# A change to a kernel

A Trainium2 kernel in Tile for eight cores. Each change is traced through the code before it is run; then its result is given, and at the end why.

## The inputs

From the reference program:

~~~python
kernel_name = 'mk_prb_d1_jaxref_r4_fc8c6e'
_drawn_inputs = setup_float32
def setup_float32(seed: int=0):
    np.random.seed(seed)
    _w = jnp.asarray
    def _L0_attn_setup():
        import jax, jax.numpy as jnp
        import numpy as np
        H = 16
        D_IN = 512
        D_H = D_IN // H
        key = jax.random.key(0)
        k1, k2, k3 = jax.random.split(key, 3)
        b, L = (2, 512)
        x = jax.random.normal(k1, (b, L, D_IN), dtype=jnp.float32)
        W_qkv = jax.random.normal(k2, (3 * D_IN, D_IN), dtype=jnp.float32) * D_IN ** (-0.5)
        W_o = jax.random.normal(k3, (D_IN, D_IN), dtype=jnp.float32) * D_IN ** (-0.5)
        return {'x': x, 'W_qkv': W_qkv, 'W_o': W_o}
    _L0_attn_in = _L0_attn_setup()
    def _L0_ffn_setup():
        import jax, jax.numpy as jnp
        import numpy as np
        EPS = 1e-06
        Q_B = 128.0
        def layer_norm(x):
            mean = jnp.mean(x, axis=-1, keepdims=True)
            var = jnp.var(x, axis=-1, keepdims=True)
            return (x - mean) / jnp.sqrt(var + EPS)
        def absmax_quant(x):
            gamma = jnp.max(jnp.abs(x), axis=-1, keepdims=True)
            x_hat = jnp.clip(x * Q_B / gamma, -Q_B + EPS, Q_B - EPS)
            return x_hat * gamma / Q_B
        def ternarize_weights(w):
            gamma = jnp.mean(jnp.abs(w))
            return jnp.sign(jnp.round(w / (gamma + EPS))) * gamma
        def bitlinear(x, w):
            xn = layer_norm(x)
            x_hat = xn + jax.lax.stop_gradient(absmax_quant(xn) - xn)
            w_hat = w + jax.lax.stop_gradient(ternarize_weights(w) - w)
            return jnp.einsum('bsd,od->bso', x_hat, w_hat)
        key = jax.random.key(0)
        k1, k2, k3 = jax.random.split(key, 3)
        B, S, D = (4, 512, 512)
        x = jax.random.normal(k1, (B, S, D), dtype=jnp.float32)
        w_fc = jax.random.normal(k2, (4 * D, D), dtype=jnp.float32) / np.sqrt(D)
        w_proj = jax.random.normal(k3, (D, 4 * D), dtype=jnp.float32) / np.sqrt(4 * D)
        return {'x': x, 'w_fc': w_fc, 'w_proj': w_proj}
    _L0_ffn_in = _L0_ffn_setup()
    _d = {'L0_attn_x': _L0_attn_in['x'], 'L0_attn_W_qkv': _L0_attn_in['W_qkv'], 'L0_attn_W_o': _L0_attn_in['W_o'], 'L0_ffn_w_fc': _L0_ffn_in['w_fc'], 'L0_ffn_w_proj': _L0_ffn_in['w_proj']}
    _x0 = _d['L0_attn_x']
    _d['L0_attn_x'] = jax.random.normal(jax.random.fold_in(jax.random.key(0), 1), (8, 1024, 512), dtype=_x0.dtype)
    del _x0
    return _d
def setup_float32(seed=0):
    import zlib
    import numpy as np
    out = dict(_drawn_inputs(seed))
    spreads = {}
    factors = {}
    for name, (base, spread) in spreads.items():
        noise = np.random.default_rng([zlib.crc32(name.encode()), seed]).standard_normal(out[name].shape)
        drawn = base * np.exp(spread * noise) if base else spread * noise
        out[name] = jnp.asarray(drawn.astype(out[name].dtype))
    for name, factor in factors.items():
        out[name] = (out[name] * factor).astype(out[name].dtype)
    return out
def setup_inputs():
    return {k: jnp.asarray(v).astype(jnp.bfloat16) for k, v in setup_float32(0).items()}
~~~

## The kernel

This version passes the check below.

~~~python
from contextlib import ExitStack
from concourse import bass, mybir
from concourse.libnrt import get_dma_mask_from_physical
from concourse.masks import make_identity
from concourse.replica_groups import CoreAddress, logical_to_physical_core_id
F32, BF16 = mybir.dt.float32, mybir.dt.bfloat16
AF, ALU, AX = mybir.ActivationFunctionType, mybir.AluOpType, mybir.AxisListType
ET = mybir.EngineType
ALL8 = [list(range(8))]
CORES = ("core_a", "core_b", "hbm")
def input_shard_spec():
    return {
        "L0_attn_x": (CORES, None, None),
        "L0_ffn_w_fc": (CORES, None),
        "L0_ffn_w_proj": (None, CORES),
    }
def route(arm, src, dst):
    base = arm.logical - arm.logical % 8
    s = logical_to_physical_core_id(base + src, arm.node_id_4)
    d = logical_to_physical_core_id(base + dst, arm.node_id_4)
    a = CoreAddress.from_physical(d)
    return a.pnc, a.rid, get_dma_mask_from_physical(s, d)
def kernel(tc, ins, outs):
    nc = tc.nc
    x, wqkv, wo = ins["L0_attn_x"], ins["L0_attn_W_qkv"], ins["L0_attn_W_o"]
    wfc, wproj, out = ins["L0_ffn_w_fc"], ins["L0_ffn_w_proj"], outs[0]
    S32 = 32 ** -0.5
    with (
        ExitStack() as stack,
        tc.sbuf_pool(name="per", bufs=1) as per,
        tc.sbuf_pool(name="ov", bufs=1) as ov,
        tc.sbuf_pool(name="wk", bufs=2) as wk,
        tc.psum_pool(name="ps", bufs=3) as ps,
        tc.psum_pool(name="pm", bufs=1) as pm,
        tc.tile_pool(name="dr", bufs=1, space=bass.MemoryType.DRAM) as dr,
        tc.manual_schedule(engines={ET.PE, ET.Activation, ET.DVE, ET.Pool, ET.SP}),
    ):
        x_sb = per.tile([128, 2, 4, 512], BF16, name="x_sb")
        xnT = per.tile([128, 4, 1024], BF16, name="xnT")
        s2b = per.tile([128, 1024], F32, name="s2b")
        woT = per.tile([128, 4, 512], BF16, name="woT")
        wfcA = per.tile([128, 8, 1024], BF16, name="wfcA")
        wpA = per.tile([128, 8, 1024], BF16, name="wpA")
        KT = per.tile([128, 12 * 342], BF16, name="KT")
        V33 = per.tile([128, 32, 4, 33], BF16, name="V33")
        O = per.tile([128, 8, 512], BF16, name="O")
        ident = per.tile([128, 128], BF16, name="ident")
        ones_b = per.tile([128, 128], BF16, name="ones_b")
        ones_f = per.tile([128, 128], F32, name="ones_f")
        mv = per.tile([128, 8, 2], F32, name="mv")
        r1 = per.tile([128, 8], F32, name="r1")
        nmr1 = per.tile([128, 8], F32, name="nmr1")
        s2 = per.tile([128, 8], F32, name="s2")
        s2p = per.tile([128, 2, 8], BF16, name="s2p")
        tmp8 = per.tile([128, 8], F32, name="tmp8")
        part = per.tile([128, 2], F32, name="part")
        partA = per.tile([128, 8, 2], F32, name="partA")
        psm = per.tile([128, 2], F32, name="psm")
        ngam = per.tile([128, 2], F32, name="ngam")
        thr = per.tile([128, 2], F32, name="thr")
        nthr = per.tile([128, 2], F32, name="nthr")
        eps5 = per.tile([128, 1], F32, name="eps5")
        m2 = per.tile([128, 4, 2], F32, name="m2")
        bq = per.tile([128, 4], F32, name="bq")
        negC = per.tile([128, 4], F32, name="negC")
        blk = per.tile([128, 4], BF16, name="blk")
        eps6 = per.tile([128, 1], F32, name="eps6")
        Rb = per.tile([128, 512], F32, name="Rb")
        off = [0]
        def early(shape, name, at=None):
            n = 2
            for s in shape[1:]:
                n *= s
            if at is not None:
                return ov.tile(shape, BF16, name=name, offset=at)
            t = ov.tile(shape, BF16, name=name, offset=off[0])
            off[0] += (n + 31) // 32 * 32
            return t
        wraw = early([128, 12, 512], "wraw")
        wT = early([128, 4, 1536], "wT")
        QN = early([128, 12 * 342], "QN")
        woraw = early([128, 4, 512], "woraw")
        wfraw = early([128, 2, 512], "wfraw")
        wpraw = early([128, 4, 256], "wpraw")
        wfT = early([128, 4, 256], "wfT")
        wpT = early([128, 2, 512], "wpT")
        wfq = early([128, 1024], "wfq", 8192)
        wpq = early([128, 1024], "wpq", 10240)
        Vc = early([128, 32, 128], "Vc", 0)
        sqs = early([128, 2, 1024], "sq")
        dg = early([128, 2, 8, 128], "dg")
        vsb2 = [early([114, 1536], f"vsb{i}") for i in range(2)]
        xr = x[0].rearrange("(jh p a) d -> jh p a d", jh=2, a=4)
        wr = wqkv.rearrange("(et p) d -> p et d", p=128)
        nc.sync.dma_start(out=x_sb[:, 0, 0:2], in_=xr[0, :, 0:2])
        nc.scalar.dma_start(out=x_sb[:, 0, 2:4], in_=xr[0, :, 2:4])
        nc.sync.dma_start(out=wraw[:, 0:4], in_=wr[:, 0:4])
        nc.scalar.dma_start(out=wraw[:, 4:8], in_=wr[:, 4:8])
        nc.sync.dma_start(out=wraw[:, 8:12], in_=wr[:, 8:12])
        nc.sync.dma_start(out=x_sb[:, 1], in_=xr[1])
        nc.sync.dma_start(out=wfraw[:], in_=wfc.rearrange("(k p) d -> p k d", p=128))
        nc.sync.dma_start(out=wpraw[:], in_=wproj.rearrange("(k p) f -> p k f", p=128))
        nc.sync.dma_start(out=woraw[:], in_=wo.rearrange("(k p) d -> p k d", p=128))
        nc.scalar.preload_act_table_set("natural_log_exp_and_others")
        make_identity(nc, ident[:])
        nc.vector.memset(ones_b[:], 1.0)
        nc.vector.memset(ones_f[:], 1.0)
        nc.vector.memset(eps5[:], 1e-5)
        nc.vector.memset(blk[:], 0.0)
        for b in range(4):
            nc.vector.memset(blk[32 * b : 32 * b + 32, b : b + 1], 1.0)
        nc.vector.memset(eps6[:], 1e-6)
        nc.vector.memset(V33[:, :, :, 32:33], 1.0)
        early_ps = [True]
        mi_n, hold = [0], [False]
        def mi(shape, dt, name):
            if early_ps[0]:
                return ps.tile(shape, dt, name=name, tag="s")
            mi_n[0] += 1
            tag = "mb" if hold[0] or mi_n[0] % 2 else "ma"
            return pm.tile(shape, dt, name=name, tag=tag, bufs=1)
        def mm(o, l, r, st, sp):
            nc.tensor.matmul(o, lhsT=l, rhs=r, start=st, stop=sp)
        def copy(eng, o, i):
            if eng is nc.scalar:
                nc.scalar.activation(o, i, AF.Copy)
            else:
                eng.tensor_copy(o, i)
        xn_tiles = {}
        def ln_half(jh, eng):
            c = slice(4 * jh, 4 * jh + 4)
            for a in range(4):
                st = wk.tile([128, 6], F32, name="bst")
                nc.vector.bn_stats(st[:], x_sb[:, jh, a])
                nc.vector.bn_aggr(mv[:, 4 * jh + a], st[:])
            v = mv[:, c, 1]
            nc.scalar.activation(tmp8[:, c], v, AF.Ln, bias=eps5[:])
            nc.scalar.activation(r1[:, c], tmp8[:, c], AF.Exp, scale=-0.5)
            nc.vector.scalar_tensor_tensor(nmr1[:, c], mv[:, c, 0], -1.0, r1[:, c], ALU.mult, ALU.mult)
            for a in range(4):
                t = 4 * jh + a
                xn = wk.tile([128, 512], BF16, name="xn", bufs=4)
                eng.tensor_scalar(xn[:], x_sb[:, jh, a], r1[:, t : t + 1], nmr1[:, t : t + 1], ALU.mult, ALU.add)
                xn_tiles[jh, a] = xn
        def ln2():
            nc.vector.tensor_tensor(s2[:], r1[:], r1[:], ALU.mult)
            nc.vector.tensor_tensor(s2[:], s2[:], mv[:, :, 1], ALU.mult)
            nc.scalar.activation(s2[:], s2[:], AF.Ln, bias=eps6[:])
            nc.scalar.activation(s2[:], s2[:], AF.Exp, scale=-0.5)
            nc.vector.tensor_copy(s2p[:, 0], s2[:])
            nc.vector.tensor_tensor(s2p[:, 1], s2[:], s2p[:, 0], ALU.subtract)
            for i in range(2):
                for jh in range(2):
                    c = slice(4 * jh, 4 * jh + 4)
                    nc.vector.tensor_tensor(dg[:, i, c], ident[:].unsqueeze(1).to_broadcast([128, 4, 128]),
                                            s2p[:, i, c].unsqueeze(2).to_broadcast([128, 4, 128]), ALU.mult)
        def s2bc(jh):
            p = mi([128, 4, 128], F32, "pmb")
            for i in range(2):
                mm(p[:], ones_b[:], dg[:, i, 4 * jh : 4 * jh + 4], i == 0, i == 1)
            nc.vector.tensor_copy(s2b[:].rearrange("q (jh p a) -> q jh a p", jh=2, a=4)[:, jh], p[:])
        def xT(jh, a0, dst, engs, pool=None):
            p = mi([128, 2, 4, 128], BF16, "pmt")
            for i in range(2):
                for dc in range(4):
                    nc.tensor.transpose(p[:, i, dc], xn_tiles[jh, a0 + i][:, dc * 128 : dc * 128 + 128], ident[:])
            d = dst[:].rearrange("q dc (jh p a) -> q jh a dc p", jh=2, a=4)
            for i in range(2):
                copy(engs[i], d[:, jh, a0 + i], p[:, i])
        def wtrans(et0, eng):
            p = mi([128, 2, 4, 128], BF16, "pmw")
            for i in range(2):
                for dc in range(4):
                    nc.tensor.transpose(p[:, i, dc], wraw[:, et0 + i, dc * 128 : dc * 128 + 128], ident[:])
            copy(eng, wT[:].rearrange("q dc (et e) -> q et dc e", e=128)[:, et0 : et0 + 2], p[:])
        bounds = [0, 86, 171, 257, 342]
        qk_eng = [0]
        def qkproj(ch, et0, engs):
            t0, t1 = bounds[ch], bounds[ch + 1]
            n = t1 - t0
            p = mi([128, 2, 2, 86], F32, "pmq")
            for qk in range(2):
                for e in range(2):
                    for dc in range(4):
                        b = 341 * qk
                        mm(p[:, qk, e, :n], wT[:, dc, (et0 + e) * 128 : (et0 + e) * 128 + 128],
                           xnT[:, dc, b + t0 : b + t1], dc == 0, dc == 3)
            for qk, dst in ((0, QN), (1, KT)):
                d = dst[:].rearrange("q (t e) -> q e t", e=12)[:, et0 : et0 + 2, t0:t1]
                copy(engs[qk], d, p[:, qk, :, :n])
        def norms(ch):
            sq = sqs
            nm = wk.tile([128, 2], F32, name="nm", bufs=1)
            dq = wk.tile([128, 2, 128], BF16, name="dq", bufs=1)
            def n1():
                q, k = QN[:, 1024 * ch : 1024 * ch + 1024], KT[:, 4 + 1024 * ch : 1028 + 1024 * ch]
                nc.vector.tensor_tensor(sq[:, 0], q, q, ALU.mult)
                nc.vector.tensor_tensor(sq[:, 1], k, k, ALU.mult)
            def n2():
                p = mi([128, 2, 8, 4], F32, "pmn")
                for i in range(2):
                    for t in range(8):
                        mm(p[:, i, t], sq[:, i, 128 * t : 128 * t + 128], blk[:], True, True)
                nc.vector.tensor_reduce(nm[:], p[:].rearrange("p i t b -> p i (t b)"), AX.X, ALU.max)
                for i in range(2):
                    nc.vector.tensor_scalar(dq[:, i], ident[:], nm[:, i : i + 1], None, ALU.mult)
            def n3():
                p = mi([128, 2, 128], F32, "pmd")
                mm(p[:], ones_b[:], dq[:], True, True)
                nc.vector.tensor_reduce(m2[:, ch], p[:], AX.X, ALU.max)
                e = bq[:, ch : ch + 1]
                nc.vector.tensor_scalar(e, m2[:, ch, 0:1], m2[:, ch, 1:2], 1e-30, ALU.mult, ALU.add)
                nc.scalar.activation(e, e, AF.Ln)
                nc.scalar.activation(e, e, AF.Exp, scale=0.5)
                nc.vector.tensor_scalar(e, e, -1.02 * S32, 70.0, ALU.mult, ALU.add)
                nc.vector.tensor_scalar(negC[:, ch : ch + 1], e, 0.0, None, ALU.min)
                ready.add(ch)
            return n1, n2, n3
        ready = set()
        qd = {}
        QR = {}
        def qstore(ch):
            t = dr.tile([128, 1024], BF16, name=f"qd{ch}")
            nc.sync.dma_start(out=t[:], in_=QN[:, 1024 * ch : 1024 * ch + 1024])
            qd[ch] = t
        def qload(ch, qc):
            t = per.tile([128, 2, 1024], BF16, name="QR", bufs=4)
            src = qd[ch][:].rearrange("(a d) j -> d a j", a=4)
            for rg in range(4):
                nc.sync.dma_start(out=t[32 * rg : 32 * rg + 32], in_=src[:, 2 * qc : 2 * qc + 2])
            QR[ch, qc] = t
        vd = dr.tile([342, 1536], BF16, name="vd")
        vsbs = {}
        def vproj(vt, ec):
            if ec == 0:
                vsbs[vt] = vsb2[vt % 2]
            p = mi([114, 512], F32, "pmv")
            tk = 682 + 114 * vt
            for dc in range(4):
                mm(p[:], xnT[:, dc, tk : tk + 114], wT[:, dc, ec * 512 : ec * 512 + 512], dc == 0, dc == 3)
            nc.vector.tensor_copy(vsbs[vt][:, ec * 512 : ec * 512 + 512], p[:])
            if ec == 2:
                nc.sync.dma_start(out=vd[114 * vt : 114 * vt + 114], in_=vsbs[vt][:])
                h0, h1 = ((0, 10), (10, 20), (20, 32))[vt]
                vf = vd[:].flatten()[1024 : 1024 + 16384 * 32].rearrange("(hh p e) -> p hh e", p=128, e=128)
                nc.sync.dma_start(out=Vc[:, h0:h1], in_=vf[:, h0:h1])
                nc.gpsimd.tensor_copy(V33[:, h0:h1, :, 0:32], Vc[:, h0:h1].rearrange("q h (b d) -> q h b d", b=4))
        Pt = {}
        def step(segs):
            P = per.tile([128, 4, 512], BF16, name="P", bufs=6)
            w = 512 // len(segs)
            h0 = segs[0][1]
            for pair in range(2):
                s = ps.tile([128, 2, 512], F32, name="s", tag="s")
                for n, (c, h, half) in enumerate(segs):
                    q = QR[h // 4, min(c, 1)]
                    jq = 256 * (h % 4) + (128 if c == 3 else 0)
                    j = 4 + 256 * h + 128 * half
                    for i in range(2):
                        b = 2 * pair + i
                        sl = slice(32 * b, 32 * b + 32)
                        rhs = q[sl, :, jq : jq + 256] if c == 0 else q[sl, (0, 0, 1, 1)[c], jq : jq + w]
                        mm(s[:, i, n * w : n * w + w], KT[sl, j : j + 128], rhs, True, True)
                nc.scalar.activation(P[:, 2 * pair : 2 * pair + 2], s[:], AF.Exp, scale=S32, bias=negC[:, h0 // 4 : h0 // 4 + 1])
            for n, (c, h, half) in enumerate(segs):
                Pt[c, h, half] = (P, n * w, w)
        tiles_of = {0: (0, 1, 2, 3), 1: (4, 5), 2: (6,), 3: (7,)}
        def pv(c, hs):
            ts = tiles_of[c]
            p = mi([128, 4, 33], F32, "pmo")
            n = 0
            for h in hs:
                for i in range(len(ts)):
                    for half in range(2):
                        P, o, w = Pt[c, h, half]
                        for b in range(4):
                            mm(p[:, n], P[:, b, o + 128 * i : o + 128 * i + 128], V33[:, 2 * h + half, b],
                               half == 0 and b == 0, half == 1 and b == 3)
                    n += 1
            rl = wk.tile([128, 4, 1], F32, name="rl")
            nc.vector.reciprocal(rl[:, :n], p[:, :n, 32:33])
            if len(hs) == 1:
                o, q, l = O[:, ts[0] : ts[0] + n, 32 * hs[0] : 32 * hs[0] + 32], p[:, :n, 0:32], rl[:, :n]
            else:
                o = O[:, ts[0], 32 * hs[0] : 32 * hs[0] + 32 * n].rearrange("q (h d) -> q h d", h=n)
                q, l = p[:, :n, 0:32], rl[:, :n]
            nc.vector.tensor_tensor(o, q, l.to_broadcast([128, n, 32]), ALU.mult)
        hT = None
        def ffn1(ft, t2):
            r, k = ft // 2, ft % 2
            p = mi([128, 512], F32, "pmf")
            for dc in range(4):
                mm(p[:], wfcA[:, r, dc * 256 + 128 * k : dc * 256 + 128 * k + 128], xnT[:, dc, 512 * t2 : 512 * t2 + 512], dc == 0, dc == 3)
            nc.vector.tensor_tensor(hT[:, ft, 512 * t2 : 512 * t2 + 512], p[:], s2b[:, 512 * t2 : 512 * t2 + 512], ALU.mult)
        AA, VV = (nc.scalar, nc.scalar), (nc.vector, nc.vector)
        ln_half(0, nc.vector)
        for i in range(4):
            wtrans(2 * i, nc.scalar)
        xT(0, 0, xnT, VV)
        xT(0, 2, xnT, VV)
        for i in range(4, 6):
            wtrans(2 * i, nc.scalar)
        for i in range(3):
            qkproj(0, 2 * i, AA)
        ln_half(1, nc.vector)
        for i in range(3, 6):
            qkproj(0, 2 * i, AA)
        qstore(0)
        qload(0, 0)
        n1, n2, n3 = norms(0)
        n1()
        for i in range(3):
            qkproj(1, 2 * i, AA)
        xT(1, 0, xnT, AA)
        n2()
        for i in range(3, 6):
            qkproj(1, 2 * i, AA)
        xT(1, 2, xnT, AA)
        n3()
        qstore(1)
        qload(1, 0)
        for ec in range(3):
            vproj(0, ec)
        nc.vector.tensor_reduce(part[:, 0:1], wfraw[:], AX.XY, ALU.add, apply_absolute_value=True)
        nc.vector.tensor_reduce(part[:, 1:2], wpraw[:], AX.XY, ALU.add, apply_absolute_value=True)
        def g_exchange():
            with tc.collective(replica_groups=ALL8, shared_outs=[partA[:]], sems=1) as cc:
                (rv,) = cc.sems
                inc = cc.remote_dma_broadcast_einops(partA[:], part[:], remote_sem=rv, repeat="R p f -> S p R f")
                cc.wait_inc(rv, inc, acquire=[partA[:]])
        g_exchange()
        def fc_trans():
            p = mi([128, 4, 2, 128], BF16, "pmx")
            for k in range(2):
                for dc in range(4):
                    nc.tensor.transpose(p[:, dc, k], wfraw[:, k, dc * 128 : dc * 128 + 128], ident[:])
            nc.vector.tensor_copy(wfT[:].rearrange("q dc (k f) -> q dc k f", k=2), p[:])
            p = mi([128, 2, 4, 128], BF16, "pmy")
            for k in range(2):
                for oc in range(4):
                    nc.tensor.transpose(p[:, k, oc], wpraw[:, oc, k * 128 : k * 128 + 128], ident[:])
            nc.vector.tensor_copy(wpT[:].rearrange("q k (oc o) -> q k oc o", oc=4), p[:])
        def gamma():
            nc.vector.tensor_reduce(psm[:], partA[:].rearrange("p r f -> p f r"), AX.X, ALU.add)
            p = mi([128, 2], F32, "pmg")
            mm(p[:], ones_f[:], psm[:], True, True)
            nc.vector.tensor_scalar(ngam[:], p[:], -(2.0 ** -20), None, ALU.mult)
            nc.vector.tensor_scalar(thr[:], ngam[:], -0.5, 0.5e-6, ALU.mult, ALU.add)
            nc.vector.tensor_scalar(nthr[:], thr[:], -1.0, None, ALU.mult)
        def ternary(i):
            raw, q, dst = ((wfT, wfq, wfcA), (wpT, wpq, wpA))[i]
            flat = raw[:].rearrange("q a b -> q (a b)")
            pos = wk.tile([128, 1024], BF16, name="pos", bufs=1)
            nc.vector.tensor_scalar(pos[:], flat, thr[:, i : i + 1], None, ALU.is_gt)
            nc.vector.scalar_tensor_tensor(q[:], flat, nthr[:, i : i + 1], pos[:], ALU.is_lt, ALU.subtract)
            with tc.collective(replica_groups=ALL8, shared_outs=[dst[:]], sems=1) as cc:
                (rv,) = cc.sems
                inc = cc.remote_dma_broadcast_einops(dst[:], q[:], remote_sem=rv, repeat="R p f -> S p R f")
                cc.wait_inc(rv, inc, acquire=[dst[:]])
        def wo_trans():
            for k0 in range(0, 4, 2):
                p = mi([128, 2, 4, 128], BF16, "pmz")
                for i in range(2):
                    for dc in range(4):
                        nc.tensor.transpose(p[:, i, dc], woraw[:, k0 + i, dc * 128 : dc * 128 + 128], ident[:])
                nc.vector.tensor_copy(woT[:].rearrange("q dc (k e) -> q k dc e", k=4)[:, k0 : k0 + 2], p[:])
        early_ps[0] = False
        fills = []
        F = lambda c, f: fills.append((c, f))
        def norm_items(ch):
            n1, n2, n3 = norms(ch)
            return [(0, n1), (400, n2), (100, n3)]
        def mix(*cols):
            n = max(map(len, cols))
            for i in range(n):
                for c in cols:
                    if i < len(c):
                        F(*c[i])
        QI = lambda ch: [(750, lambda i=i: qkproj(ch, 2 * i, VV)) for i in range(6)]
        VI = lambda vt: [(1050, lambda ec=ec: vproj(vt, ec)) for ec in range(3)]
        SL = lambda ch: [(0, lambda: (qstore(ch), qload(ch, 0)))]
        mix([(900, fc_trans)] + QI(2)[:4], norm_items(1) + [(100, gamma), (0, lambda: ternary(0))])
        mix(QI(2)[4:] + SL(2) + VI(1), [(0, lambda: ternary(1)), (0, ln2)])
        mix(QI(3), norm_items(2) + [(600, lambda: s2bc(0)), (600, lambda: s2bc(1))])
        mix(SL(3) + VI(2), norm_items(3))
        F(900, wo_trans)
        def start_late():
            nonlocal hT
            hT = ov.tile([128, 16, 1024], BF16, name="hT", offset=0)
        F(0, start_late)
        F(0, lambda: late_tiles())
        F(0, lambda: rsum1())
        for t2 in range(2):
            for ft in range(16):
                F(1050, lambda ft=ft, t2=t2: ffn1(ft, t2))
        done = [0.0]
        def run_fill(target):
            while fills and done[0] < target:
                c, f = fills.pop(0)
                done[0] += c
                f()
        stepsA = [[(0, h, half)] for h in range(16) for half in range(2)]
        stepsB = [[(1, h, 0), (1, h, 1)] for h in range(16)]
        for c in (2, 3):
            stepsB += [[(c, h + i, half) for i in range(2) for half in range(2)] for h in range(0, 16, 2)]
        pend = []
        def after(segs):
            hs = [h for c, h, half in segs if half == 1]
            if hs:
                pend.append((segs[0][0], hs))
        gel = [False]
        def gelu():
            gel[0] = True
            for jh in range(2):
                for g in range(4):
                    v = hT[:, 4 * g : 4 * g + 4, 512 * jh : 512 * jh + 512]
                    nc.scalar.activation(v, v, AF.Gelu, scale=ngam[:, 0:1])
            nc.scalar.preload_act_table_set("natural_log_exp_and_others")
        st_sb = per.tile([128, 8, 2], F32, name="st_sb")
        sc = per.tile([128, 8], F32, name="sc")
        nmu = per.tile([128, 8], F32, name="nmu")
        def late_tiles():
            nonlocal t2b, h2s, hs2, ob
            t2b = ov.tile([128, 8, 512], BF16, name="t2b", offset=32768)
            hs2 = ov.tile([128, 8, 512], BF16, name="hs2", offset=40960)
            ob = [ov.tile([128, 512], BF16, name=f"ob{i}", offset=49152 + 1024 * i) for i in range(2)]
            h2s = ov.tile([128, 16, 512], BF16, name="h2", offset=51200)
        t2b = h2s = hs2 = ob = None
        def h_tok(ft, jh, a):
            return hT[:, ft, 512 * jh + a : 512 * jh + 512 : 4]
        def fold(jh, k):
            v = hT[:, :, 512 * jh : 512 * jh + 512]
            A = nc.vector.tensor_tensor
            if k < 8:
                A(h2s[:, 2 * k : 2 * k + 2], v[:, 2 * k : 2 * k + 2], v[:, 2 * k : 2 * k + 2], ALU.mult)
            elif k < 12:
                g = 2 * (k - 8)
                A(h2s[:, g : g + 2], h2s[:, g : g + 2], h2s[:, 8 + g : 10 + g], ALU.add)
                A(hs2[:, g : g + 2], v[:, g : g + 2], v[:, 8 + g : 10 + g], ALU.add)
            else:
                A(h2s[:, 0:4], h2s[:, 0:4], h2s[:, 4:8], ALU.add)
                A(hs2[:, 0:4], hs2[:, 0:4], hs2[:, 4:8], ALU.add)
        def stats(jh):
            p = mi([128, 4, 2], F32, "pms")
            for a in range(4):
                for i, src in enumerate((hs2, h2s)):
                    for g in range(4):
                        mm(p[:, a, i : i + 1], src[:, g, a:512:4], ones_b[:, 0:1], g == 0, g == 3)
            nc.vector.tensor_scalar(st_sb[:, 4 * jh : 4 * jh + 4], p[:], 1.0 / 2048, None, ALU.mult)
        def stats_fin2(jh):
            c = slice(4 * jh, 4 * jh + 4)
            mu, ms = st_sb[:, c, 0], st_sb[:, c, 1]
            t = tmp8[:, c]
            nc.vector.tensor_scalar(nmu[:, c], mu, -1.0, None, ALU.mult)
            nc.vector.tensor_tensor(t, mu, mu, ALU.mult)
            nc.vector.tensor_tensor(t, ms, t, ALU.subtract)
            nc.vector.tensor_scalar(t, t, 0.0, None, ALU.max)
            nc.scalar.activation(t, t, AF.Ln, bias=eps6[:])
            nc.scalar.activation(sc[:, c], t, AF.Exp, scale=-0.5)
            nc.vector.tensor_scalar(sc[:, c], sc[:, c], ngam[:, 1:2], None, ALU.mult)
        def rsum1():
            v = wpA[:].rearrange("q r (k o) -> q (r k) o", k=2)
            w = hs2[:]
            nc.gpsimd.tensor_tensor(w, v[:, 0:8], v[:, 8:16], ALU.add)
            for n in (4, 2, 1):
                nc.gpsimd.tensor_tensor(w[:, 0:n], w[:, 0:n], w[:, n : 2 * n], ALU.add)
        def rsum2():
            p = mi([128, 512], F32, "pmr")
            mm(p[:], ones_b[:], hs2[:, 0], True, True)
            nc.vector.tensor_copy(Rb[:], p[:])
        yp = {}
        ysb = {}
        def ffn2(t, part_, tag="ma"):
            a, jh = t // 2, t % 2
            if part_ == 0:
                yp[t] = pm.tile([128, 512], F32, name="yp", tag=tag, bufs=1)
                hold[0] = True
            p = yp[t]
            for ft in range(4 * part_, 4 * part_ + 4):
                mm(p[:], h_tok(ft, jh, a), wpA[:, ft // 2, (ft % 2) * 512 : (ft % 2) * 512 + 512], ft == 0, ft == 15)
            if part_ == 3:
                hold[0] = False
                c = 4 * jh + a
                u = wk.tile([128, 512], F32, name="u", bufs=4)
                nc.vector.tensor_copy(u[:], p[:])
                yp[t] = u
        def comb(t):
            a, jh = t // 2, t % 2
            c, u = 4 * jh + a, yp[t]
            nc.vector.scalar_tensor_tensor(u[:], Rb[:], nmu[:, c : c + 1], u[:], ALU.mult, ALU.add)
            merge(t, lambda o, base: nc.vector.scalar_tensor_tensor(o, u[:], sc[:, c : c + 1], base, ALU.mult, ALU.add), ("f",))
        parts = {t: set() for t in range(8)}
        def merge(t, add, got):
            a, jh = t // 2, t % 2
            base = t2b[:, t] if parts[t] else x_sb[:, jh, a]
            parts[t].update(got)
            if len(parts[t]) < 5:
                add(t2b[:, t], base)
                return
            o = ob[t % 2]
            add(o[:], base)
            send(t, o)
        oTs = {}
        def otrans(t, d0, d1):
            p = mi([128, 4, 128], BF16, "pmot")
            for dc in range(d0, d1):
                nc.tensor.transpose(p[:, dc], O[:, t, dc * 128 : dc * 128 + 128], ident[:])
            oT = wk.tile([128, 4, 128], BF16, name="oT", bufs=3)
            nc.vector.tensor_copy(oT[:, d0:d1], p[:, d0:d1])
            oTs[t] = oT
        def oproj(t, d0, d1):
            a, jh = t // 2, t % 2
            oT = oTs[t]
            q = mi([128, 512], F32, "pmop")
            for dc in range(d0, d1):
                mm(q[:], oT[:, dc], woT[:, dc], dc == d0, dc == d1 - 1)
            merge(t, lambda o, base: nc.vector.tensor_tensor(o, q[:], base, ALU.add), range(d0, d1))
        def send(t, ob_):
            a, jh = t // 2, t % 2
            rv = col.sems[t]
            for arm in tc.SwitchCoreId([ET.Pool, ET.SP], n=128):
                me = arm.logical % 8
                pnc, rid, mask = route(arm, me, 0)
                col.remote_dma(gd[t, me], ob_[:], remote_sem=rv, pid=pnc, routing_id=rid, dma_engine_mask=mask)
                if me == 0:
                    n = sum(bin(route(arm, q, 0)[2]).count("1") for q in range(8))
                    col.wait_inc(rv, n, acquire=[gd[t]])
                    nc.sync.dma_start(out=o_t[a, jh], in_=gd[t])
        gd = nc.dram_tensor("gath", [8, 8, 128, 512], BF16)
        o_t = out.rearrange("r (jh p a) d -> a jh r p d", jh=2, a=4)
        col = None
        def open_gather():
            nonlocal col
            col = stack.enter_context(tc.collective(replica_groups=ALL8, shared_outs=[gd[:]], sems=8))
        def OP(t, d0=0, d1=4):
            F(100 * (d1 - d0), lambda: otrans(t, d0, d1))
            F(262 * (d1 - d0), lambda: oproj(t, d0, d1))
        late_c = []
        F(300, rsum2)
        F(0, gelu)
        F(0, open_gather)
        def first_pair():
            for pt in range(4):
                for a in range(2):
                    ffn2(2 * a, pt, ("ma", "mb")[a])
        F(8400, first_pair)
        for t in range(4):
            OP(t)
        order = [(0, 1), (1, 1), (2, 0), (2, 1), (3, 0), (3, 1)]
        ops = []
        for a, jh in order:
            ops += [(1050, lambda t=2 * a + jh, pt=pt: ffn2(t, pt)) for pt in range(4)]
        side = []
        for jh in range(2):
            side += [(0, lambda jh=jh, k=k: fold(jh, k)) for k in range(13)]
            side += [(300, lambda jh=jh: stats(jh)), (0, lambda jh=jh: stats_fin2(jh))]
            side += [(0, lambda t=2 * a + jh: comb(t)) for a in range(2)]
        for k, it in enumerate(ops):
            F(*it)
            for _ in range(2 if k >= 2 else 1):
                if side:
                    F(*side.pop(0))
            if k % 4 == 3 and k >= 11:
                a, jh = order[k // 4]
                late_c.append(2 * a + jh)
            if not side:
                while late_c:
                    t = late_c.pop(0)
                    F(0, lambda t=t: comb(t))
        GEL = 13000
        tot = sum(c for c, _ in fills)
        rate = (tot + 3000 - GEL) / 62
        done[0] = 0.0
        steps = stepsA + stepsB
        for i, segs in enumerate(steps):
            c, h = segs[0][:2]
            while (h // 4, min(c, 1)) not in QR or h // 4 not in ready:
                if c:
                    qload(h // 4, 1)
                else:
                    cc, f = fills.pop(0)
                    done[0] += cc
                    f()
            g0 = gel[0]
            step(segs)
            run_fill(rate * (i + 0.5) + GEL * g0)
            while pend and i >= 5:
                pv(*pend.pop(0))
            after(segs)
            run_fill(rate * (i + 1) + GEL * g0)
            if i == 32 + 17:
                for t in (4, 5):
                    OP(t)
            if i == 32 + 25:
                OP(6)
            if i == 32 + 30:
                OP(7, 0, 3)
        run_fill(1e18)
        while pend:
            pv(*pend.pop(0))
        OP(7, 3, 4)
        run_fill(1e18)
        stack.close()
~~~

## The check

Each version is built for the chip and then run in the instruction-level simulator with its race detector on. The run must end, and the outputs must be finite and agree with the reference within bounds. A version can fail by a data race, a semaphore race, a deadlock, NaN or inf, wrong values, a read of memory that it has not written, or a refusal by the build. The simulator fills memory that was never written with NaN and refuses most reads of bytes that still belong to an earlier tile. Tile gives a tile its slot at its first write; tiles of one tag take their slots in the order in which the code first writes them, while other ready work may be reordered; a deadlock over slots is found when the kernel is built.

## Change 1, to the kernel above

~~~diff
--- before.py
+++ after.py
@@ -78,18 +78,18 @@
             return t
         wraw = early([128, 12, 512], "wraw")
         wT = early([128, 4, 1536], "wT")
-        QN = early([128, 12 * 342], "QN")
         woraw = early([128, 4, 512], "woraw")
         wfraw = early([128, 2, 512], "wfraw")
         wpraw = early([128, 4, 256], "wpraw")
-        wfT = early([128, 4, 256], "wfT")
-        wpT = early([128, 2, 512], "wpT")
-        wfq = early([128, 1024], "wfq", 8192)
-        wpq = early([128, 1024], "wpq", 10240)
-        Vc = early([128, 32, 128], "Vc", 0)
+        QN = early([128, 12 * 342], "QN")
+        Vc = early([128, 32, 128], "Vc")
         sqs = early([128, 2, 1024], "sq")
-        dg = early([128, 2, 8, 128], "dg")
         vsb2 = [early([114, 1536], f"vsb{i}") for i in range(2)]
+        wfT = early([128, 4, 256], "wfT", 0)
+        wpT = early([128, 2, 512], "wpT", 2048)
+        wfq = early([128, 1024], "wfq", 4096)
+        wpq = early([128, 1024], "wpq", 6144)
+        dg = early([128, 2, 8, 128], "dg", 8192)
         xr = x[0].rearrange("(jh p a) d -> jh p a d", jh=2, a=4)
         wr = wqkv.rearrange("(et p) d -> p et d", p=128)
         nc.sync.dma_start(out=x_sb[:, 0, 0:2], in_=xr[0, :, 0:2])
@@ -112,12 +112,12 @@
         nc.vector.memset(eps6[:], 1e-6)
         nc.vector.memset(V33[:, :, :, 32:33], 1.0)
         early_ps = [True]
-        mi_n, hold = [0], [False]
+        mi_n, hold = [0], [None]
         def mi(shape, dt, name):
             if early_ps[0]:
                 return ps.tile(shape, dt, name=name, tag="s")
             mi_n[0] += 1
-            tag = "mb" if hold[0] or mi_n[0] % 2 else "ma"
+            tag = {"ma": "mb", "mb": "ma"}[hold[0]] if hold[0] else ("ma", "mb")[mi_n[0] % 2]
             return pm.tile(shape, dt, name=name, tag=tag, bufs=1)
         def mm(o, l, r, st, sp):
             nc.tensor.matmul(o, lhsT=l, rhs=r, start=st, stop=sp)
@@ -152,7 +152,7 @@
             for i in range(2):
                 for jh in range(2):
                     c = slice(4 * jh, 4 * jh + 4)
-                    nc.vector.tensor_tensor(dg[:, i, c], ident[:].unsqueeze(1).to_broadcast([128, 4, 128]),
+                    nc.gpsimd.tensor_tensor(dg[:, i, c], ident[:].unsqueeze(1).to_broadcast([128, 4, 128]),
                                             s2p[:, i, c].unsqueeze(2).to_broadcast([128, 4, 128]), ALU.mult)
         def s2bc(jh):
             p = mi([128, 4, 128], F32, "pmb")
@@ -231,14 +231,14 @@
             QR[ch, qc] = t
         vd = dr.tile([342, 1536], BF16, name="vd")
         vsbs = {}
-        def vproj(vt, ec):
+        def vproj(vt, ec, eng=None):
             if ec == 0:
                 vsbs[vt] = vsb2[vt % 2]
             p = mi([114, 512], F32, "pmv")
             tk = 682 + 114 * vt
             for dc in range(4):
                 mm(p[:], xnT[:, dc, tk : tk + 114], wT[:, dc, ec * 512 : ec * 512 + 512], dc == 0, dc == 3)
-            nc.vector.tensor_copy(vsbs[vt][:, ec * 512 : ec * 512 + 512], p[:])
+            copy(eng or nc.vector, vsbs[vt][:, ec * 512 : ec * 512 + 512], p[:])
             if ec == 2:
                 nc.sync.dma_start(out=vd[114 * vt : 114 * vt + 114], in_=vsbs[vt][:])
                 h0, h1 = ((0, 10), (10, 20), (20, 32))[vt]
@@ -291,7 +291,7 @@
             p = mi([128, 512], F32, "pmf")
             for dc in range(4):
                 mm(p[:], wfcA[:, r, dc * 256 + 128 * k : dc * 256 + 128 * k + 128], xnT[:, dc, 512 * t2 : 512 * t2 + 512], dc == 0, dc == 3)
-            nc.vector.tensor_tensor(hT[:, ft, 512 * t2 : 512 * t2 + 512], p[:], s2b[:, 512 * t2 : 512 * t2 + 512], ALU.mult)
+            nc.vector.tensor_tensor(hT[:, t2, ft], p[:], s2b[:, 512 * t2 : 512 * t2 + 512], ALU.mult)
         AA, VV = (nc.scalar, nc.scalar), (nc.vector, nc.vector)
         ln_half(0, nc.vector)
         for i in range(4):
@@ -311,6 +311,15 @@
         n1()
         for i in range(3):
             qkproj(1, 2 * i, AA)
+        for i, raw in enumerate((wfraw, wpraw)):
+            pos = wk.tile([128, 1024], BF16, name="pos", bufs=1)
+            nc.scalar.activation(pos[:], raw[:].rearrange("q a b -> q (a b)"), AF.Abs, accum_out=part[:, i : i + 1])
+        def g_exchange():
+            with tc.collective(replica_groups=ALL8, shared_outs=[partA[:]], sems=1) as cc:
+                (rv,) = cc.sems
+                inc = cc.remote_dma_broadcast_einops(partA[:], part[:], remote_sem=rv, repeat="R p f -> S p R f")
+                cc.wait_inc(rv, inc, acquire=[partA[:]])
+        g_exchange()
         xT(1, 0, xnT, AA)
         n2()
         for i in range(3, 6):
@@ -320,15 +329,7 @@
         qstore(1)
         qload(1, 0)
         for ec in range(3):
-            vproj(0, ec)
-        nc.vector.tensor_reduce(part[:, 0:1], wfraw[:], AX.XY, ALU.add, apply_absolute_value=True)
-        nc.vector.tensor_reduce(part[:, 1:2], wpraw[:], AX.XY, ALU.add, apply_absolute_value=True)
-        def g_exchange():
-            with tc.collective(replica_groups=ALL8, shared_outs=[partA[:]], sems=1) as cc:
-                (rv,) = cc.sems
-                inc = cc.remote_dma_broadcast_einops(partA[:], part[:], remote_sem=rv, repeat="R p f -> S p R f")
-                cc.wait_inc(rv, inc, acquire=[partA[:]])
-        g_exchange()
+            vproj(0, ec, nc.scalar)
         def fc_trans():
             p = mi([128, 4, 2, 128], BF16, "pmx")
             for k in range(2):
@@ -386,7 +387,7 @@
         F(900, wo_trans)
         def start_late():
             nonlocal hT
-            hT = ov.tile([128, 16, 1024], BF16, name="hT", offset=0)
+            hT = ov.tile([128, 2, 16, 512], BF16, name="hT", offset=0)
         F(0, start_late)
         F(0, lambda: late_tiles())
         F(0, lambda: rsum1())
@@ -413,7 +414,7 @@
             gel[0] = True
             for jh in range(2):
                 for g in range(4):
-                    v = hT[:, 4 * g : 4 * g + 4, 512 * jh : 512 * jh + 512]
+                    v = hT[:, jh, 4 * g : 4 * g + 4]
                     nc.scalar.activation(v, v, AF.Gelu, scale=ngam[:, 0:1])
             nc.scalar.preload_act_table_set("natural_log_exp_and_others")
         st_sb = per.tile([128, 8, 2], F32, name="st_sb")
@@ -427,23 +428,29 @@
             h2s = ov.tile([128, 16, 512], BF16, name="h2", offset=51200)
         t2b = h2s = hs2 = ob = None
         def h_tok(ft, jh, a):
-            return hT[:, ft, 512 * jh + a : 512 * jh + 512 : 4]
+            return hT[:, jh, ft, a:512:4]
+        def scratch(jh):
+            if jh == 0:
+                return h2s[:], hs2[:]
+            return wfcA[:].rearrange("q r (k o) -> q (r k) o", k=2), xnT[:].rearrange("q d (k o) -> q (d k) o", k=2)
         def fold(jh, k):
-            v = hT[:, :, 512 * jh : 512 * jh + 512]
+            v = hT[:, jh]
+            sq, sm = scratch(jh)
             A = nc.vector.tensor_tensor
             if k < 8:
-                A(h2s[:, 2 * k : 2 * k + 2], v[:, 2 * k : 2 * k + 2], v[:, 2 * k : 2 * k + 2], ALU.mult)
+                eng = nc.vector if k in (3, 7) else nc.gpsimd
+                eng.tensor_tensor(sq[:, 2 * k : 2 * k + 2], v[:, 2 * k : 2 * k + 2], v[:, 2 * k : 2 * k + 2], ALU.mult)
             elif k < 12:
                 g = 2 * (k - 8)
-                A(h2s[:, g : g + 2], h2s[:, g : g + 2], h2s[:, 8 + g : 10 + g], ALU.add)
-                A(hs2[:, g : g + 2], v[:, g : g + 2], v[:, 8 + g : 10 + g], ALU.add)
+                A(sq[:, g : g + 2], sq[:, g : g + 2], sq[:, 8 + g : 10 + g], ALU.add)
+                A(sm[:, g : g + 2], v[:, g : g + 2], v[:, 8 + g : 10 + g], ALU.add)
             else:
-                A(h2s[:, 0:4], h2s[:, 0:4], h2s[:, 4:8], ALU.add)
-                A(hs2[:, 0:4], hs2[:, 0:4], hs2[:, 4:8], ALU.add)
+                A(sq[:, 0:4], sq[:, 0:4], sq[:, 4:8], ALU.add)
+                A(sm[:, 0:4], sm[:, 0:4], sm[:, 4:8], ALU.add)
         def stats(jh):
             p = mi([128, 4, 2], F32, "pms")
             for a in range(4):
-                for i, src in enumerate((hs2, h2s)):
+                for i, src in enumerate(scratch(jh)[::-1]):
                     for g in range(4):
                         mm(p[:, a, i : i + 1], src[:, g, a:512:4], ones_b[:, 0:1], g == 0, g == 3)
             nc.vector.tensor_scalar(st_sb[:, 4 * jh : 4 * jh + 4], p[:], 1.0 / 2048, None, ALU.mult)
@@ -458,6 +465,7 @@
             nc.scalar.activation(t, t, AF.Ln, bias=eps6[:])
             nc.scalar.activation(sc[:, c], t, AF.Exp, scale=-0.5)
             nc.vector.tensor_scalar(sc[:, c], sc[:, c], ngam[:, 1:2], None, ALU.mult)
+            st_ok.add(jh)
         def rsum1():
             v = wpA[:].rearrange("q r (k o) -> q (r k) o", k=2)
             w = hs2[:]
@@ -474,21 +482,31 @@
             a, jh = t // 2, t % 2
             if part_ == 0:
                 yp[t] = pm.tile([128, 512], F32, name="yp", tag=tag, bufs=1)
-                hold[0] = True
+                hold[0] = tag
             p = yp[t]
             for ft in range(4 * part_, 4 * part_ + 4):
                 mm(p[:], h_tok(ft, jh, a), wpA[:, ft // 2, (ft % 2) * 512 : (ft % 2) * 512 + 512], ft == 0, ft == 15)
             if part_ == 3:
-                hold[0] = False
+                hold[0] = None
                 c = 4 * jh + a
                 u = wk.tile([128, 512], F32, name="u", bufs=4)
-                nc.vector.tensor_copy(u[:], p[:])
                 yp[t] = u
-        def comb(t):
+                if jh in st_ok:
+                    comb(t, p)
+                else:
+                    nc.vector.tensor_copy(u[:], p[:])
+                    raw.append(t)
+        st_ok, raw = set(), []
+        def comb_raw(jh):
+            for t in [t for t in raw if t % 2 == jh][:1]:
+                raw.remove(t)
+                comb(t)
+        def comb(t, src=None):
             a, jh = t // 2, t % 2
             c, u = 4 * jh + a, yp[t]
-            nc.vector.scalar_tensor_tensor(u[:], Rb[:], nmu[:, c : c + 1], u[:], ALU.mult, ALU.add)
+            nc.vector.scalar_tensor_tensor(u[:], Rb[:], nmu[:, c : c + 1], (src or u)[:], ALU.mult, ALU.add)
             merge(t, lambda o, base: nc.vector.scalar_tensor_tensor(o, u[:], sc[:, c : c + 1], base, ALU.mult, ALU.add), ("f",))
+            yp[t] = None
         parts = {t: set() for t in range(8)}
         def merge(t, add, got):
             a, jh = t // 2, t % 2
@@ -535,7 +553,6 @@
         def OP(t, d0=0, d1=4):
             F(100 * (d1 - d0), lambda: otrans(t, d0, d1))
             F(262 * (d1 - d0), lambda: oproj(t, d0, d1))
-        late_c = []
         F(300, rsum2)
         F(0, gelu)
         F(0, open_gather)
@@ -543,30 +560,27 @@
             for pt in range(4):
                 for a in range(2):
                     ffn2(2 * a, pt, ("ma", "mb")[a])
+        for t in range(5):
+            if t < 4:
+                F(250, lambda t=t: otrans(t, 0, 4))
+            if t > 0:
+                F(1050, lambda t=t: oproj(t - 1, 0, 4))
         F(8400, first_pair)
-        for t in range(4):
-            OP(t)
         order = [(0, 1), (1, 1), (2, 0), (2, 1), (3, 0), (3, 1)]
         ops = []
-        for a, jh in order:
-            ops += [(1050, lambda t=2 * a + jh, pt=pt: ffn2(t, pt)) for pt in range(4)]
-        side = []
+        for n, (a, jh) in enumerate(order):
+            ops += [(1050, lambda t=2 * a + jh, pt=pt, n=n: ffn2(t, pt, ("ma", "mb")[n % 2])) for pt in range(4)]
+        side = [(0, lambda: [fold(j, k) for j in range(2) for k in range(8)]), None, None]
         for jh in range(2):
-            side += [(0, lambda jh=jh, k=k: fold(jh, k)) for k in range(13)]
+            side += [(0, lambda jh=jh, k=k: fold(jh, k)) for k in range(8, 13)]
             side += [(300, lambda jh=jh: stats(jh)), (0, lambda jh=jh: stats_fin2(jh))]
-            side += [(0, lambda t=2 * a + jh: comb(t)) for a in range(2)]
-        for k, it in enumerate(ops):
+            side += [(0, lambda jh=jh: comb_raw(jh))] * 3
+        for it in ops:
             F(*it)
-            for _ in range(2 if k >= 2 else 1):
-                if side:
-                    F(*side.pop(0))
-            if k % 4 == 3 and k >= 11:
-                a, jh = order[k // 4]
-                late_c.append(2 * a + jh)
-            if not side:
-                while late_c:
-                    t = late_c.pop(0)
-                    F(0, lambda t=t: comb(t))
+            if side and (s := side.pop(0)):
+                F(*s)
+        for s in side:
+            F(*s)
         GEL = 13000
         tot = sum(c for c, _ in fills)
         rate = (tot + 3000 - GEL) / 62
@@ -589,8 +603,10 @@
             after(segs)
             run_fill(rate * (i + 1) + GEL * g0)
             if i == 32 + 17:
-                for t in (4, 5):
-                    OP(t)
+                F(250, lambda: otrans(4, 0, 4))
+                F(250, lambda: otrans(5, 0, 4))
+                F(1050, lambda: oproj(4, 0, 4))
+                F(1050, lambda: oproj(5, 0, 4))
             if i == 32 + 25:
                 OP(6)
             if i == 32 + 30:
@@ -600,4 +616,5 @@
             pv(*pend.pop(0))
         OP(7, 3, 4)
         run_fill(1e18)
+        assert not raw and all(len(p) == 5 for p in parts.values())
         stack.close()
~~~

### Trace

1. The diff, hunk by hunk.
   - Overlay `ov`: woraw, wfraw, wpraw, QN, Vc, sq, wfT, wpT, wfq, wpq and dg get new byte offsets.
   - `hold` holds a tag instead of a flag; `mi` chooses the opposite of tag `ma` or `mb`.
   - The `dg` products move from DVE to Pool.
   - `vproj` takes an engine; the three `vproj(0, ec)` calls evacuate on ScalarE.
   - The layout of `hT` becomes `[128, 2, 16, 512]` in ffn1, gelu, `h_tok` and `fold`.
   - `part` comes from an Abs activation with `accum_out`, and `g_exchange` moves earlier.
   - `scratch(1)` reuses wfcA and xnT; most squares move to Pool.
   - `st_ok`, `raw` and `comb_raw` decide when `comb` runs, and it may read PSUM directly; this touches wk tag `u`, bufs=4.
   - otrans/oproj for t=0..3 go before `first_pair`; `ops` alternate tags; the side list is rebuilt; an assert is added.

2. Overlay, in bytes per partition: wraw 0..12288, wT ..24576, woraw ..28672, wfraw ..30720, wpraw ..32768. QN takes 8208 padded to 8224, ..40992. Vc goes to 49184, sq to 53280, and the two vsb tiles to 59424. Over wraw lie wfT 0..2048, wpT ..4096, wfq ..6144, wpq ..8192 and dg ..12288.
   - Is wraw still read when these are written? Its last reader is `wtrans(10)`, in the early code; `fc_trans` and `ln2` are fills. Closed.
   - Late tiles: hT 0..32768 covers wT, woraw, wfraw, wpraw, wfT..dg. Their last users (vproj(2), wo_trans, fc_trans, ternary, s2bc) all precede `F(0, start_late)`.
   - t2b 32768..40960 lies on QN. hs2 40960..49152 lies on QN's tail and Vc. ob and h2 lie on Vc's last 32 bytes, sq and vsb. The last QN, Vc, sq and vsb users are in SL(3), VI(2) and norms(3), also before `start_late`.

3. PSUM tags. In `first_pair`, t=0 holds ma and t=2 holds mb, and no `mi` call falls inside that single closure. In `ops`, n=0 holds ma, so `pv` between its parts uses mb, as does `stats` between those of n=2 and n=4. Meanwhile ma was read by `tensor_copy` or `comb` at part 3. No tile is awaited whose reader comes later in program order.

4. Engine legality. `dg`, `ident`, `s2p`, `hT`, h2s and wfcA are all SBUF, so Pool never meets PSUM. `comb(t, p)` reads Rb in SBUF and p in PSUM: one PSUM tensor input, which the Trainium skill's PSUM page permits. ScalarE evacuates `[114, 512]` from PSUM to vsb.

5. Abs. `wfraw` `[128, 2, 512]` and `wpraw` `[128, 4, 256]` both flatten to 1024 elements, matching `pos`. `part[:, i:i+1]` is fp32, both columns are written, and `g_exchange` reads them afterwards. The Trainium skill's ScalarE page lists abs as filler in every table set and gives ACTIVATE an fp32 accumulator along the free dimension, so the preloaded set suffices. The later sum over ranks and the -(2.0 ** -20) scaling are unchanged. The exchange runs at the same program point on every core and keeps its place before the ternary collectives.

6. `hT`. ffn1 writes `hT[:, t2, ft]`, 512 wide; gelu covers jh 0..1 with g 0..3, four rows each, so all 16 rows. `h_tok` takes `a:512:4`, 128 elements. The token index 4p+a within each half is preserved.

7. Scratch. wfcA regrouped is `[128, 16, 512]` and xnT is `[128, 8, 512]`. Squares fill rows 0..15 (k=3 and 7 on DVE). Then k=8..11 add row g+8 into row g and write sm rows 0..7, and k=12 folds to 4 rows. `scratch(jh)[::-1]` yields (sum, squares), matching the former (hs2, h2s).
   - Does anything still read wfcA or xnT? Their last readers are the 32 ffn1 fills, ahead of rsum2. The remote writes into wfcA were acquired in `ternary(0)`. hs2 from rsum1 is read by rsum2 before fold k=8. Closed.

8. Does the earlier otrans(0..3) read O before all heads are written? Costs: 19900 up to wo_trans, +33600 for ffn1, +300 for rsum2 = 53800. Then 1000+4200, 8400, 25200 and 600 give tot=93200. rate = 83200/62 ≈ 1342. gelu and otrans(0) need a target above 53800. At i=39 the last target is 53677; at i=40 it is 54348. Thus they come at i=40. The c=0 heads end at step 31 and their last pv runs at i=32, so O tiles 0..3 are complete. Tiles 4 and 5 are appended at i=49 (last c=1 pv at 48), tile 6 at 57 (last at 56), and 7's first three blocks at 62 (heads to 11, pv at 62 before the append). Closed. At most two oT are live in the pipeline, against bufs=3.

9. The comb schedule. Side items after op k: k=0 all squares; 3..7 fold(0); 8 stats; 9 fin; 10..12 comb_raw(0); 13..17 fold(1); 18, 19 stats and fin; 20..22 comb_raw(1).
   - t=0 and 2 become raw in first_pair, t=1 at k=3, t=3 at k=7. t=4 at k=11 is direct (st_ok holds 0 since k=9), t=5 at k=15 is raw, t=6 at k=19 direct, t=7 at k=23 direct.
   - comb_raw(0) takes 0 and 2; comb_raw(1) takes 1, 3, 5. `raw` ends empty. Every t gathers "f" and blocks 0..3, so the assert holds. The earlier loop variable `raw` is rebound to the list before any fill calls ffn2.

10. Tag `u`, four slots. At k=7 four are live: 0, 2, 1, 3. t=4 at k=11 uses the slot freed by comb(0) at k=10. t=5 at k=15 finds 0, 2 and 4 already combined.
   - At k=19 t=6 needs a slot while 1, 3 and 5 are live, and comb(1) comes only at k=20. Is that a deadlock? Only three slots are held, because t=4's was finished at k=11. Slots come from a free pool, so the fourth serves t=6. A strict rotation would instead wait on t=1's slot and jam DVE. Allocation by free pool closes it, but this is the tightest place.

11. Sends. comb(0) and comb(2) send from ob[0] in succession, with the tracked rewrite after the remote read; the order is identical on all cores. Each t has its own semaphore `col.sems[t]`, and `open_gather` precedes them. Pool's squares are queued at k=0, before core 0's waits at k≥10, so those waits hold up no producer they need.

12. Weighing. Offsets, layouts, head completeness, PSUM tags and semaphores close by their lines. The riskiest new access is the u tile of t=6 at k=19; the direct `comb(4, p)` at k=11 leaves one free slot for it. A lesser doubt is `src or u` on a tile object, which no printed line shows to fail. The forecast is a pass.

Verdict before the run: it passes the check (chance of passing: 71 in 100).

### Result

The version passed the check.

## Why change 1 passed

A near version deadlocked:

~~~text
concourse.bass_interp.DeadlockException: Deadlock detected!
Tile u_2930 (needed by I-2931, InstTensorCopy from kernel.py::490) is waiting for a slot of tag 'u' (without tag= or offset=, a tile's tag is its name) of pool 'wk' (bufs=4); all of that tag's slots are held by u_2479, u_2485, u_2650, u_2788.
Tile pms_2952 (needed by I-2953, InstMatmult from kernel.py::123) is waiting for a slot of tag 'ma' of pool 'pm' (bufs=1); all of that tag's slots are held by yp_2812.
If the tiles on a line above must be live at the same time, raise bufs= for their tag or give some of them another tag.
[cut]
~~~

From that version to this one (the hunks that bear on the fault; 6 others are left out):

~~~diff
--- before.py
+++ after.py
@@ -560,15 +566,14 @@
             if t > 0:
                 F(1050, lambda t=t: oproj(t - 1, 0, 4))
+        F(8400, first_pair)
         order = [(0, 1), (1, 1), (2, 0), (2, 1), (3, 0), (3, 1)]
         ops = []
         for n, (a, jh) in enumerate(order):
             ops += [(1050, lambda t=2 * a + jh, pt=pt, n=n: ffn2(t, pt, ("ma", "mb")[n % 2])) for pt in range(4)]
-        side = []
+        side = [(0, lambda: [fold(j, k) for j in range(2) for k in range(8)]), None, None]
         for jh in range(2):
-            side += [(0, lambda jh=jh: [fold(jh, k) for k in range(8)])]
-            side += [None] * 5 if jh == 0 else []
             side += [(0, lambda jh=jh, k=k: fold(jh, k)) for k in range(8, 13)]
             side += [(300, lambda jh=jh: stats(jh)), (0, lambda jh=jh: stats_fin2(jh))]
-            side += [(0, lambda jh=jh: comb_raw(jh))] * 2
+            side += [(0, lambda jh=jh: comb_raw(jh))] * 3
         for it in ops:
             F(*it)
~~~

It passes because a `u` slot is free whenever `ffn2` reaches part 3. `u` has `bufs=4`; tiles 0 and 2 (`first_pair`), 1 (k=3) and 3 (k=7) fill it. The entry `side = [..., None, None]` puts `stats(0)` at k=8, `stats_fin2(0)` at k=9 and the first `comb_raw(0)` at k=10, which ends tile 0's use of its slot. At k=11 tile 4 takes that slot, and `if jh in st_ok: comb(t, p)` finishes it at once. The use peaks at four again at k=19 (1, 3, 5 and 6), never five.

The near version had `[None] * 5` after the squares: folds at k=6 to 10, `stats(0)` at k=11, `stats_fin2(0)` at k=12, `comb_raw(0)` at k=13. Tile 4's part 3 at k=11 therefore met an empty `st_ok` and needed a fifth `u` for its `tensor_copy`, the message's `u_2930`. That copy alone would free `yp_2812`, the `ma` tile that `pms_2952` waits for; without `stats(0)` no `comb_raw` can free a `u`. The mapping of ids to tiles is recounted from the code. The rule, from the message: a tile waits until a slot of its tag is released.

Its `* 2` would also have left tiles 4 and 5 uncombined; not run.

On a chip. No chip run of this version is shown, and a pass in the simulator leaves that open.

The trace in hindsight. The forecast was right. Steps 9 and 10 decided it: the side schedule by k, then the live `u` tiles, with tile 4 using "the slot freed by comb(0) at k=10". Both steps are true. Step 11 reaches a true end by an idle reason: `col.wait_inc` as called here executes nothing and holds no engine, so the place of Pool's squares before it decides nothing; core 0's later accesses of `gd[t]`, such as its store to `o_t`, wait for the count. The recount gives the same tot=93200, rate about 1342, gelu at i=40 and the same overlay offsets.

Step 10's closing rested on slots coming from a free pool. Under the strict rotation it weighed, tile 6 would have waited on tile 1's slot, and the pass rules that out for this build. The doubt over `src or u` is settled too: the direct path ran with a tile as `src`.

To carry over. When work that frees a tag's slots is rescheduled among interleaved steps, list by step which tiles of that tag are live, and check that the step allocating one beyond `bufs` comes after a release that does not itself need the PSUM tile this step still holds.
